# A change to a kernel

A Trainium2 kernel in raw Bass. Each change is traced through the code before it is run; then its result is given, and at the end why.

## The inputs

From the reference program:

~~~python
kernel_name = 'mk_cond_resid_d4_seqx_r4_20ee24'
~~~

The reference program's inputs, by name, type and shape:

~~~text
x: float32 [4, 512, 512]
cond_2048: float32 [4, 512]
L0_cond_W_emb: float32 [512, 1024]
L0_cond_b_emb: float32 [1024]
L0_cond_g_norm: float32 [512]
L0_cond_W_qkv: float32 [512, 1536]
L0_cond_g_q: float32 [32]
L0_cond_g_k: float32 [32]
L0_cond_W_out: float32 [512, 512]
L1_cond_W_ih: float32 [512, 1536]
L1_cond_W_hh: float32 [512, 1536]
L1_cond_b_ih: float32 [1536]
L1_cond_b_hh: float32 [1536]
L3_cond_b: float32 [512]
~~~

## The kernel

This version passes the check below. Parts that the changes do not touch are left out, as marked.

~~~python
import math
import concourse.bass as bass
from concourse import mybir
from contextlib import ExitStack
F32 = mybir.dt.float32
BF16 = mybir.dt.bfloat16
ALU = mybir.AluOpType
ACT = mybir.ActivationFunctionType
AX = mybir.AxisListType
B, T, D, HEADS = 4, 512, 512, 16
P = 128
C = D // P
NG = 4
DH = D // HEADS
TAPS = B
PAD = TAPS - 1
TP = T + PAD
TB = T // P
NI = C * B
EPS = 1e-6
NS = C * B
R_COND, R_GN, R_B3, R_BES, R_BEH, R_BN, R_GQ, R_GK, NR = 0, 4, 5, 6, 7, 8, 9, 10, 11
def build(nc, x, vec, w_emb, w_qk, w_v, w_out, w_rz, w_n, w_hh, b_rz, out):
    with ExitStack() as ctx:
        def sb(name, shape, dt=F32):
            return ctx.enter_context(nc.sbuf_tensor(name, shape, dt))
        def sem(name):
            return ctx.enter_context(nc.semaphore(name))
        ps = ctx.enter_context(nc.psum_tensor("ps", [P, 8 * 512], F32))
        bank = [ps[:, 512 * i:512 * i + 512] for i in range(8)]
        whh = sb("whh", [P, C, 3 * D])
        seq = sb("seq", [P, NI, TP])
        vecT = sb("vecT", [P, C, NR])
        ident = sb("ident", [P, P])
        arena = sb("arena", [P, 36608])
        def at(first, n):
            return arena[:, first:first + n]
        used = [0]
        def take(n):
            used[0] += n
            return at(used[0] - n, n)
# ... lines 42 to 55 left out
        NPT = 3
# ... lines 57 to 73 left out
        tap = sb("tap", [P, TAPS, NI])
        b3x = sb("b3x", [P, NI])
# ... lines 76 to 78 left out
        PQ, PK, SS, OB = 4, 5, 6, 7
# ... lines 80 to 100 left out
        SLOT, RING, HALF = 384, 16, 8
        ring = at(19456, RING * SLOT).rearrange("p (s n) -> p s n", s=RING)
        gi_d = nc.dram_tensor("gi_d", (T // 32, B, 32, 2 * NG, P), F32).ap()
# ... lines 104 to 108 left out
        UNIT = (("n", 0), ("n", 1), (0, 0), (0, 1), ("n", 2), (1, 0), (1, 1), ("n", 3), (2, 0), (2, 1))
        FINAL, LAST_N = (PQ, PK, 0, 1), (SS, OB, PQ, PK)
        def broadcast(v):
            return v.rearrange("(a n) -> a n", a=1).broadcast_to([P, v.shape[0]])
        def gate_of(c):
            return gi_n.rearrange("p (h b c) t -> p h c b t", h=2, c=2)[:, c // 2, c % 2]
        def load_ring(e, half, first, batches=B):
            slots = slice(HALF * half, HALF * half + HALF)
            for g in range(NG):
                e.dma_start(ring[32 * g:32 * g + batches, slots, 0:2 * P],
                            gi_d[first // 32, 0:batches, first % 32:first % 32 + HALF, 2 * g:2 * g + 2, :].rearrange("b t q n -> b t (q n)")
                            ).then_inc(s_ring[half], 16)
        seq2 = at(25600, NI * TP).rearrange("p (i t) -> p i t", i=NI)
        used[0] = 33840
        def tile(shape):
            v = take(math.prod(shape[1:]))
            if len(shape) == 2:
                return v
            if len(shape) == 3:
                return v.rearrange("p (a b) -> p a b", a=shape[1])
            return v.rearrange("p (a b c) -> p a b c", a=shape[1], b=shape[2])
        NH = NI // 2
        HS = 3 * NH
        hb = tile([P, 2, 2, HS + 1])
        trn = tile([P, 2, 2, P])
# ... lines 134 to 137 left out
        prd = tile([P, 8 * NI * 2 * TAPS])
        st = {n: sem(n) for n in ("s_clear", "s_open", "s_h", "s_rn", "s_z", "s_tr", "s_sig", "s_pre",
                                  "s_tanh", "s_seed_rn", "s_seed_z", "s_x3", "s_pool", "s_rzpart", "s_ataken", "s_npart", "s_nfree",
                                  "s_nseed", "s_npair")}
        s_kept = [sem("s_kept0"), sem("s_kept1")]
        s_apair = [sem("s_apair0"), sem("s_apair1")]
        RN, RZ, FA, FN = (0, 1), (2, 3), 4, 5
        N_CLEAR = 8
        def h_of(u, h):
            return hb[:, u, h, 0:HS].rearrange("p (i s) -> p i s", s=3)[:, :, 2]
        def first_rows(e, groups):
            e.wait_ge(g_take, len(UNIT) + 2)
            for g in groups:
                e.dma_start(ring[32 * g + B - 1:32 * g + B, :, 0:2 * P],
                            stg[B - 1][0:RING, 2 * P * g:2 * P * g + 2 * P]).then_inc(s_first, 16)
        def has_v(n):
            return n < 0 or (n % 4 >= 2 and n // 4 + 1 < B)
        def has_out(n):
            return n >= 4 and n % 4 < 2
        def v_of(n, i):
            return n // 4 + 1, 2 * (n % 2) + i
        def out_of(n, i):
            return n // 4 - 1, 2 * (n % 2) + i
        def has_x(n):
            return n in (1, 5, 9)
        with nc.Block() as block:
            @block.sync
            def _(e):
                for c in range(0, 2):
                    e.dma_start(seq_cb[:, c, 0, PAD:TP], x[:, c, 0, :]).then_inc(l_x0[c], 16)
                e.dma_start(vecT[:].rearrange("p c r -> p (c r)"), vec).then_inc(l_vec, 16)
                e.wait_ge(l_emb[1], 16)
                for c in range(2):
                    e.dma_start(wqk[:, c].rearrange("p s k n -> p (s k n)"), w_qk[:, c, :]).then_inc(l_qk[c], 16)
                e.dma_start(wv.rearrange("p k n -> p (k n)"), w_v).then_inc(l_v, 16)
                for c in range(2, C):
                    e.dma_start(wqk[:, c].rearrange("p s k n -> p (s k n)"), w_qk[:, c, :]).then_inc(l_qk[c], 16)
                e.dma_start(seq_cb[:, :, 1, PAD:TP], x[:, :, 1, :]).then_inc(l_x[0], 16)
                e.dma_start(wout.rearrange("p k n -> p (k n)"), w_out).then_inc(l_out, 16)
                for b in range(2, B):
                    e.dma_start(seq_cb[:, :, b, PAD:TP], x[:, :, b, :]).then_inc(l_x[b - 1], 16)
                e.dma_start(whh[:].rearrange("p k n -> p (k n)"), w_hh).then_inc(s_whh, 16)
                e.wait_ge(p_v, TB * B)
                e.dma_start(w_all[:, 8 * D:12 * D], w_n).then_inc(s_wn, 16)
                for s in range(2):
                    e.wait_ge(p_proj[s], NS)
                e.dma_start(w_all[:, 0:8 * D], w_rz).then_inc(s_wih, 16)
                for s in range(2):
                    e.wait_ge(d_n[s], NS)
                e.dma_start(bias_rz, broadcast(b_rz[0:2 * D])).then_inc(g_bias, 16)
                e.dma_start(bias_hh, broadcast(b_rz[2 * D:4 * D])).then_inc(g_bias, 16)
                for b in range(B - 1):
                    e.wait_ge(g_take, UNIT.index((b, 1)) + 1)
                    for q in range(P // 32):
                        e.dma_start(gi_d[q, b].rearrange("t j n -> t (j n)"), stg[b][32 * q:32 * q + 32]).then_inc(g_store[b], 16)
                e.wait_ge(g_clear, 1)
                for g in range(NG):
                    v = b_rz[4 * D + P * g:4 * D + P * g + P]
                    e.dma_start(ring[32 * g:32 * g + B, :, 2 * P:SLOT],
                                v.rearrange("(a s n) -> a s n", a=1, s=1).broadcast_to([B, RING, P])).then_inc(s_bhn, 16)
                for b in range(B - 1):
                    e.wait_ge(g_store[b], P // 32 * 16)
                for half in range(2):
                    load_ring(e, half, HALF * half, B - 1)
                e.wait_ge(s_bhn, NG * 16)
                e.wait_ge(s_whh, 16)
                first_rows(e, (0, 1))
            @block.gpsimd
            def _(e):
                def wait(sem_, n):
                    e.wait_ge(sem_, n)
                    e.sem_inc(s_apart, 1)
                def add_shift(b):
                    for c in range(C):
                        wait(d_xn, C * b + c + 1)
                        e.tensor_scalar(xnT[:, c], xnT[:, c], modT[:, 1, c, b:b + 1], 0.0, ALU.add, ALU.add
                                        ).then_inc(g_xn, 1)
                def add_first(n):
                    wait(a_exp, 8 * n + 4)
                    if n:
                        wait(p_sum, n)
                    e.tensor_tensor(acc, pT[:, (4 * n) % NPT], pT[:, (4 * n + 1) % NPT], ALU.add).then_inc(g_acc, 1)
                def add_third(n):
                    wait(g_acc, 3 * n + 1)
                    wait(a_exp, 8 * n + 6)
                    e.tensor_tensor(acc, acc, pT[:, (4 * n + 2) % NPT], ALU.add).then_inc(g_acc, 1)
                def add_last(n):
                    wait(g_acc, 3 * n + 2)
                    wait(a_exp, 8 * n + 8)
                    e.tensor_tensor(acc, acc, pT[:, (4 * n + 3) % NPT], ALU.add).then_inc(g_acc, 1)
                e.memset(ident[:], 0.0).then_inc(g_const, 1)
                wait(g_const, 1)
                e.affine_select(out=ident[:], in_=ident[:], compare_op=ALU.not_equal, fill=1.0, base=0,
                                pattern=[[-1, P]], channel_multiplier=1).then_inc(g_const, 1)
                e.memset(seq[:, :, 0:PAD], 0.0).then_inc(g_const, 1)
                for n in range(NS):
                    add_first(n)
                    if has_x(n):
                        add_shift(n // 4 + 1)
                    add_third(n)
                    if n + 1 < NS:
                        add_last(n)
            @block.scalar
            def _(e):
                def squares_x(b):
                    if b:
                        e.wait_ge(l_x[b - 1], 16)
                        e.wait_ge(p_xs, C * b)
                    for c in range(C):
                        if b == 0:
                            e.wait_ge(l_x0[c], 16)
                        e.activation(xsq[:, c], seq_cb[:, c, b, PAD:TP], ACT.Square).then_inc(a_xsq, 1)
                def rms_x(b):
                    e.wait_ge(p_xs, C * b + C)
                    if b:
                        e.wait_ge(d_xn, C * b)
                    e.activation(rxb, bank[SS], ACT.Ln, bias=eps[:], scale=1.0 / D).then_inc(a_rx, 1)
                    e.wait_ge(a_rx, 2 * b + 1)
                    e.activation(rxb, rxb, ACT.Exp, scale=-0.5).then_inc(a_rx, 1)
                def keep(s, n):
                    e.wait_ge(p_proj[s], n + 1)
                    if n:
                        e.wait_ge(d_n[s], n)
                    e.activation(raw[:, s], bank[PQ + s], ACT.Copy).then_inc(a_raw[s], 1)
                    if n:
                        e.wait_ge(p_norm[s], n)
                    e.activation(sqb[:, s], bank[PQ + s], ACT.Square).then_inc(a_sq[s], 1)
                def rms(s, n):
                    e.wait_ge(p_norm[s], n + 1)
                    e.activation(rnb[:, s], bank[SS], ACT.Ln, bias=eps[:], scale=1.0 / DH).then_inc(a_ln[s], 1)
                    e.wait_ge(a_ln[s], n + 1)
                    e.activation(rnb[:, s], rnb[:, s], ACT.Exp, scale=-0.5).then_inc(a_rn[s], 1)
                def values(n, i):
                    b, t = v_of(n, i)
                    e.wait_ge(p_v, TB * b + t + 1)
                    if b >= 2:
                        e.wait_ge(p_pv, 4 * C * (b - 1))
                    e.activation(v_nat[:, b % 2, t], bank[PQ + i], ACT.Copy).then_inc(a_v, 1)
                def tops(n):
                    e.wait_ge(p_top, n + 1)
                    e.activation(mT[:], bank[SS], ACT.Copy).then_inc(a_top, 1)
                def exponentials(n, j):
                    i = 4 * n + j
                    if i >= NPT:
                        e.wait_ge(p_pv, i - NPT + 1)
                        m, k = divmod(i - NPT, 4)
                        e.wait_ge(g_acc, 3 * m + max(k, 1))
                    for h in range(2):
                        e.wait_ge(p_st, 2 * i + h + 1)
                        e.activation(pT[:, i % NPT, 2 * h:2 * h + 2].rearrange("p g t -> p (g t)"),
                                     ps[:, 1024 * h:1024 * h + 1024], ACT.Exp).then_inc(a_exp, 1)
                def invert(n):
                    e.wait_ge(p_sum, n + 1)
                    if n:
                        e.wait_ge(d_o, n)
                    e.activation(rsum, bank[SS], ACT.Ln).then_inc(a_lsum, 1)
                    e.wait_ge(a_lsum, n + 1)
                    e.activation(rsum, rsum, ACT.Exp, scale=-1.0).then_inc(a_rsum, 1)
                for c in range(2, C):
                    e.dma_start(seq_cb[:, c, 0, PAD:TP], x[:, c, 0, :]).then_inc(l_x0[c], 16)
                for k in range(C):
                    e.dma_start(wemb[:, k].rearrange("p q G n -> p (q G n)"), w_emb[:, 2 * D * k:2 * D * k + 2 * D]
# ... lines 300 to 355 left out
            def _(e):
                def scale_x(b):
                    e.wait_ge(a_rx, 2 * b + 2)
                    if b:
                        for s in range(2):
                            e.wait_ge(p_proj[s], C * b)
                        e.wait_ge(p_v, TB * b)
                    for c in range(C):
                        e.scalar_tensor_tensor(xnT[:, c], seq_cb[:, c, b, PAD:TP], modT[:, 0, c, b:b + 1], rxb,
                                               ALU.mult, ALU.mult).then_inc(d_xn, 1)
                def norm(s, n):
                    g = (gqs[:], vecT[:, 0, R_GK:R_GK + 1])[s]
                    e.wait_ge(a_rn[s], n + 1)
                    if n >= 3:
                        e.wait_ge(p_st, 8 * (n - 3) + 8)
                    e.scalar_tensor_tensor((qT, kT)[s][:, n % 3], raw[:, s], g, rnb[:, s], ALU.mult, ALU.mult
                                           ).then_inc(d_n[s], 1)
                def maxima(n, j):
                    e.wait_ge(p_s, 4 * n + j + 1)
                    for h in range(2):
                        e.tensor_reduce(top[:, n % 2, NG * j + 2 * h:NG * j + 2 * h + 2],
                                        ps[:, 1024 * h:1024 * h + 1024].rearrange("p (g n) -> p g n", g=2),
                                        AX.X, ALU.max).then_inc(d_max, 1)
                def split(n):
                    m = top[:, n % 2].rearrange("p (t g) -> p t g", t=TB)
                    th = top_h[:].rearrange("p t (g i) -> p t g i", g=NG)
                    e.wait_ge(d_max, 8 * n + 8)
                    if n:
                        e.wait_ge(p_top, n)
                    e.tensor_scalar(th[:, :, :, 0], m, -1.0, None, ALU.mult).then_inc(d_hi, 1)
                    e.wait_ge(d_hi, n + 1)
                    e.scalar_tensor_tensor(th[:, :, :, 1], m, -1.0, th[:, :, :, 0], ALU.mult, ALU.subtract
                                           ).then_inc(d_top, 1)
                def heads_out(n):
                    b, c = divmod(n, C)
                    e.wait_ge(a_rsum, n + 1)
                    if b >= 2:
                        e.wait_ge(p_out, C * (b - 1))
                    e.tensor_tensor(oT[:, b % 2, c], bank[OB], rsum, ALU.mult).then_inc(d_o, 1)
                def add_out(n, i):
                    b, c = out_of(n, i)
                    e.wait_ge(p_out, C * b + c + 1)
                    e.tensor_tensor(seq_cb[:, c, b, PAD:TP], seq_cb[:, c, b, PAD:TP], bank[PQ + i], ALU.add
                                    ).then_inc(d_out, 1)
                def take(u):
# ... lines 401 to 405 left out
                    else:
                        if b == 2 and q == 0:
                            e.wait_ge(g_store[0], P // 32 * 16)
                        part = slice(D * q, D * q + D)
                        e.tensor_tensor(stg[b][:, part], bank[PQ + u % 2], bias_rz[:, part], ALU.add).then_inc(g_take, 1)
                def sum_biases():
                    e.wait_ge(g_bias, 32)
                    e.tensor_tensor(bias_rz, bias_rz, bias_hh, ALU.add).then_inc(g_sum, 1)
                    e.wait_ge(g_sum, 1)
                k = d_const
# ... lines 416 to 427 left out
                e.wait_ge(l_vec, 16)
                e.tensor_scalar(gqs[:], vecT[:, 0, R_GQ:R_GQ + 1], float(DH) ** -0.5, None, ALU.mult).then_inc(k, 1)
                e.wait_ge(p_emb, 1)
                e.transpose(sT[:], bank[PQ][:, 0:256].rearrange("p (q c i) -> p q c i", q=2, c=C)).then_inc(d_turn, 1)
# ... lines 432 to 436 left out
                e.scalar_tensor_tensor(modT[:, 0], modT[:, 0], 1.0, vecT[:, :, R_GN:R_GN + 1].broadcast_to([P, C, B]),
                                       ALU.add, ALU.mult).then_inc(d_mod, 1)
                e.wait_ge(d_mod, 3)
                scale_x(0)
# ... lines 441 to 450 left out
                for c in range(C):
                    d = wout[:, c, P * c:P * c + P]
                    e.tensor_tensor(d, d, ident[:], ALU.add).then_inc(d_wout, 1)
                for c in range(C):
                    items = slice(B * c, B * c + B)
# ... lines 456 to 510 left out
                for q in range(2):
                    part = slice(D * q, D * q + D)
                    e.wait_ge(g_last, q + 1)
                    e.tensor_tensor(stg[B - 1][:, part], bank[2 + q], bias_rz[:, part], ALU.add).then_inc(g_take, 1)
            @block.tensor
            def _(e):
                def product(dst, w, v, start, stop):
                    for g in range(NG):
                        rows = slice(32 * g, 32 * g + 32)
                        last = e.matmul(dst[rows], w[:, rows], v, start=start, stop=stop)
                    return last
                def sums_x(b):
                    if b == 0:
                        e.wait_ge(d_const, 4)
                    else:
                        e.wait_ge(a_top, 4 * (b - 1) + 2)
                    for k in range(C):
                        e.wait_ge(a_xsq, C * b + k + 1)
                        product(bank[SS], ones[:], xsq[:, k], k == 0, k == C - 1).then_inc(p_xs, 1)
# ... lines 530 to 546 left out
                def free(e, m, i, n):
                    if m >= -2 and has_v(m):
                        b, t = v_of(m, i)
                        e.wait_ge(a_v, TB * b + t + 1)
                    elif has_out(m):
                        b, c = out_of(m, i)
                        e.wait_ge(d_out, C * b + c + 1)
                    elif n >= 1:
                        e.wait_ge(a_sq[i], n)
                def norm(s, n):
# ... lines 557 to 566 left out
                    e.wait_ge(a_sq[s], n + 1)
                    product(bank[SS], onesb[:], sqb[:, s], True, True).then_inc(p_norm[s], 1)
                def value_tile(n, i, chunks):
                    b, t = v_of(n, i)
# ... lines 571 to 596 left out
                def tile_x(n, i, chunks):
                    if has_v(n):
                        value_tile(n, i, chunks)
                    elif has_out(n):
                        out_tile(n, i, chunks)
                def scores(n, j):
# ... lines 603 to 612 left out
                    last.then_inc(p_s, 1)
                def gates(first, last):
                    rows = slice(PAD, PAD + P)
                    for p in range(first, last):
# ... lines 617 to 631 left out
                        if k == C - 1:
                            done.then_inc(g_unit, 1)
                def out_last(c, chunks):
                    for k in chunks:
# ... lines 636 to 642 left out
                    if C - 1 in chunks:
                        done.then_inc(p_out, 1)
                def gates_last():
                    rows = slice(PAD, PAD + P)
                    for q in range(2):
                        for k in range(C):
                            if q == 0:
                                e.wait_ge(d_out, C * (B - 1) + k + 1)
                            done = product(bank[2 + q], seq[:, B * k + B - 1, rows], wrz[:, k, D * q:D * q + D], k == 0, k == C - 1)
                        done.then_inc(g_last, 1)
                    for c in range(C):
                        for k in range(C):
                            done = product(bank[LAST_N[c]][:, 0:P], wn[:, k, P * c:P * c + P], seq[:, B * k + B - 1, rows],
                                           k == 0, k == C - 1)
                        done.then_inc(g_n, 1)
                def turn_tops(n):
                    if n + 1 < NS:
                        e.wait_ge(a_ln[1], n + 2)
                    else:
                        e.wait_ge(a_lsum, n - 1)
                    e.wait_ge(d_top, n + 1)
                    for t in range(TB):
                        last = product(bank[SS][:, P * t:P * t + P], top_h[:, t], ident_h[:], True, True)
                    last.then_inc(p_top, 1)
# ... lines 667 to 695 left out
                def sums(n):
                    e.wait_ge(a_top, min(n + 2, NS))
                    if has_x(n + 1):
                        e.wait_ge(a_rx, 2 * ((n + 1) // 4 + 1) + 1)
                    e.wait_ge(g_acc, 3 * n + (3 if n + 1 < NS else 2))
                    terms = [acc] if n + 1 < NS else [acc, pT[:, (4 * n + 3) % NPT]]
                    for i, src in enumerate(terms):
# ... lines 703 to 706 left out
                def weigh_late(n, j):
                    if j >= 2:
                        weigh(n, j - 2)
                    elif n:
                        weigh(n - 1, j + 2)
                        if j:
                            sums(n - 1)
# ... lines 714 to 796 left out
        AW, NW = 114, 55
        CW = 2 * NW
        RZ_AT = [min(AW * j, 2 * D - AW) for j in range(-(-2 * D // AW))]
        N_AT = [min(a, T - NW) for a in range(P, T, NW)]
        RZ_BLOCKS = [(g, first) for g in range(P // 32, T // 32) for first in RZ_AT]
        N_BLOCKS = [(first, c, b) for first in N_AT for c in range(C) for b in (0, 2)]
        BODIES = 2 * len(N_BLOCKS)
        NRZ = len(RZ_BLOCKS)
        assert NRZ <= BODIES and 4 * BODIES <= T
        blk = tile([P, 2, AW])
        used[0] = 7168
        a_fixed = tile([P, C, P])
        a_moving = tile([P, C, AW])
        n_fixed = tile([P, 2, P])
        n_moving = tile([P, 2, CW])
        NB, POOL_OPS, END_OPS = 8, 7, 13
        wide = NB * NI
        s_store, s_end = sem("out_store"), sem("s_end")
        def conv_part(i):
            return prd[:, wide * i:wide * i + wide].rearrange("p (i s) -> p i s", s=NB)
        def along(v):
            return v.rearrange("p (i s) -> p i s", s=1).broadcast_to([P, NI, NB])
        def conv_product(e, src, k, t):
            return e.tensor_tensor(conv_part(k), along(tap[:, k]), src[:, :, bass.ds(t + k, NB)], ALU.mult)
        def conv_halves(e):
            return e.tensor_tensor(prd[:, 4 * wide:6 * wide], prd[:, 0:2 * wide], prd[:, 2 * wide:4 * wide], ALU.add)
        stores = [(P * i, P, 4 * j, 4) for i in range(TB - 1) for j in range(4)]
        stores += [(T - P, 64, 0, NI), (T - 64, 32, 0, NI), (T - 32, 32, 0, NI)]
        def store(e, first, n, item, items):
            if first + n < T:
                e.wait_ge(st["s_pool"], POOL_OPS * ((first + n) // NB))
            else:
                e.wait_ge(s_end, END_OPS)
            e.dma_start(out[:, item:item + items, first:first + n], seq[:, item:item + items, first:first + n]).then_inc(s_store, 16)
        with nc.Block() as block:
            @block.sync
            def _(e):
                def bring_rz(q, v):
                    if q >= NRZ:
                        e.sem_inc(s_apair[v], 32)
                        return
                    g, first = RZ_BLOCKS[q]
                    ks = slice(2 * v, 2 * v + 2)
                    if first == 0:
                        e.dma_start(a_fixed[:, ks, :].rearrange("p k (b t) -> p (k b) t", b=B),
                                    seq[:, 2 * B * v:2 * B * v + 2 * B, PAD + 32 * g:PAD + 32 * g + 32]).then_inc(s_apair[v], 16)
                    else:
                        e.sem_inc(s_apair[v], 16)
                    e.dma_start(a_moving[:, ks, :], wrz[:, ks, first:first + AW]).then_inc(s_apair[v], 16)
                def bring_n(r):
                    first, c, b = N_BLOCKS[r // 2]
                    e.dma_start(n_fixed, wn[:, 2 * (r % 2):2 * (r % 2) + 2, P * c:P * c + P]).then_inc(st["s_npair"], 16)
                    for i in range(2):
                        e.dma_start(n_moving[:, i].rearrange("p (b t) -> p b t", b=2),
                                    seq_cb[:, 2 * (r % 2) + i, b:b + 2, PAD + first:PAD + first + NW]).then_inc(st["s_npair"], 16)
                def keep(q):
                    e.wait_ge(st["s_ataken"], q + 2)
                    g, first = RZ_BLOCKS[q]
                    skip = RZ_AT[-2] + AW - first if first == RZ_AT[-1] else 0
                    rows = gi_d[g].rearrange("b t j n -> (b t) (j n)")
                    e.dma_start(rows[:, first + skip:first + AW], blk[:, q % 2, skip:AW]).then_inc(s_kept[q % 2], 16)
                def next_half(first):
                    if first % 32 == 0 and first >= P:
                        done = len(RZ_AT) * (first // 32 - P // 32 + 1)
                        for i in range(2):
                            e.wait_ge(s_kept[i], 16 * (1 + (done + 1 - i) // 2))
                    e.wait_ge(st["s_seed_z"], 2 * (first - HALF))
                    load_ring(e, first // HALF % 2, first)
                for i in range(2):
# ... lines 866 to 891 left out
                    store(e, *s)
                e.wait_ge(s_store, 16 * len(stores))
            @block.vector
            def _(e):
                def step(t, u):
                    def count(v):
                        return v if isinstance(v, int) else e.snap(v)
                    half = (count(2 * t + 1), count(2 * t + 2))
                    h4 = count(2 * t + 4)
                    now = count(t + PAD)
                    def turn_rn(h):
                        e.wait_ge(st["s_rn"], half[h])
                        e.transpose(trn[:, h].rearrange("p q (i c s) -> p q c i s", c=2, s=2)[:, :, :, :, 0],
                                    bank[RN[h]][:, 0:P].rearrange("p (q c i) -> p q c i", q=2, c=2)
                                    ).then_inc(st["s_tr"], 1)
                    def turn_z(h):
                        e.wait_ge(st["s_z"], half[h])
                        e.transpose(trz[:, h].rearrange("p (i c) -> p c i", c=2),
                                    bank[RZ[h]][:, 0:64].rearrange("p (c i) -> p c i", c=2)
                                    ).then_inc(st["s_tr"], 1)
                    def scan_n(h):
                        e.wait_ge(st["s_sig"], half[h])
                        e.tensor_tensor_scan(pre[:, h], r_d0[:, h], trn[:, h, 1, 0:2 * NH], 0.0,
                                             ALU.mult, ALU.add).then_inc(st["s_pre"], 1)
                    def scan_h(h):
                        e.wait_ge(st["s_tanh"], half[h])
                        e.tensor_tensor_scan(hb[:, 1 - u, h, 0:HS], z_d0[:, h], hb[:, u, h, 1:HS + 1], 0.0,
                                             ALU.mult, ALU.add).then_inc(st["s_h"], 1)
                    turn_rn(0)
                    turn_z(0)
                    scan_n(0)
                    turn_rn(1)
                    scan_h(0)
                    turn_z(1)
                    scan_n(1)
                    scan_h(1)
                    e.wait_ge(st["s_h"], h4)
                    x_now = seq[:, :, bass.ds(now, 1)].rearrange("p (h c b) t -> p h c (b t)", h=2, c=2)
                    e.tensor_tensor(x_now, x_now,
                                    hb[:, 1 - u, :, 0:HS].rearrange("p h (b c s) -> p h c b s", c=2, s=3)[:, :, :, :, 2],
                                    ALU.add).then_inc(st["s_x3"], 1)
                def take_rz(q):
                    e.wait_ge(st["s_rzpart"], 2 * q + 2)
                    if q >= NRZ:
                        e.sem_inc(st["s_ataken"], 1)
                        return
                    first = RZ_BLOCKS[q][1]
                    e.wait_ge(s_kept[q % 2], 16 * (1 + q // 2))
                    e.tensor_tensor(blk[:, q % 2], bank[FA][:, 0:AW], bias_rz[:, first:first + AW], ALU.add
                                    ).then_inc(st["s_ataken"], 1)
                def seed_n(r):
                    if r:
                        e.wait_ge(st["s_nfree"], r)
                    c = N_BLOCKS[r][1]
                    e.tensor_copy(bank[FN][:, 0:CW], vecT[:, c, R_BN:R_BN + 1].broadcast_to([P, CW])).then_inc(st["s_nseed"], 2)
                def take_n(r):
                    first, c, b = N_BLOCKS[r]
                    e.wait_ge(st["s_npart"], 2 * r + 2)
                    e.tensor_copy(gate_of(c)[:, b:b + 2, first:first + NW], bank[FN][:, 0:CW].rearrange("p (b t) -> p b t", b=2)
                                  ).then_inc(st["s_nfree"], 1)
# ... lines 952 to 959 left out
                            seed_n(q // 2)
                        if v == 2:
                            take_rz(q)
                        if v == 3 and q % 2 == 1:
                            take_n(q // 2)
                with e.Fori(2 * BODIES, T // 2) as it:
                    for v in range(2):
                        step(it * 2 + v, v)
                t, done = T - NB, s_end
                e.wait_ge(st["s_pool"], POOL_OPS * (T // NB - 1))
                e.wait_ge(st["s_x3"], T)
                for k in range(TAPS):
                    conv_product(e, seq, k, t).then_inc(done, 1)
                e.wait_ge(done, 4)
                conv_halves(e).then_inc(done, 1)
                e.wait_ge(done, 5)
                e.tensor_tensor(seq2[:, :, t + PAD:T + PAD], conv_part(4), conv_part(5), ALU.add).then_inc(done, 1)
                e.wait_ge(done, 6)
                for k in range(TAPS):
                    conv_product(e, seq2, k, t).then_inc(done, 1)
                e.wait_ge(done, 10)
                conv_halves(e).then_inc(done, 1)
                e.wait_ge(done, 11)
                e.tensor_tensor(conv_part(6), conv_part(4), conv_part(5), ALU.add).then_inc(done, 1)
                e.wait_ge(done, 12)
                e.tensor_tensor(seq[:, :, t:T], conv_part(6), along(b3x[:]), ALU.add).then_inc(done, 1)
            @block.scalar
            def _(e):
                e.wait_ge(st["s_clear"], N_CLEAR)
                n_in = trn[:, :, 1, 0:2 * NH].rearrange("p h (i s) -> p h i s", s=2)[:, :, :, 1]
                def bring(t):
                    e.activation(n_in, gi_n[:, :, bass.ds(t, 1)].rearrange("p (h i) a -> p h (i a)", h=2), ACT.Copy)
                def seed_rn(h, s):
                    e.activation(bank[RN[h]][:, 0:P].rearrange("p (q n) -> p q n", q=2),
                                 at(19456 + SLOT * s + 64 * h, 512).rearrange("p (q w) -> p q w", q=2)[:, :, 0:64], ACT.Copy).then_inc(st["s_seed_rn"], 1)
                def seed_z(h, s):
                    e.activation(bank[RZ[h]][:, 0:64], ring[:, s, P + 64 * h:P + 64 * h + 64], ACT.Copy
                                 ).then_inc(st["s_seed_z"], 1)
                e.wait_ge(s_ring[0], 16 * NG)
                e.wait_ge(s_first, 16 * NG)
                for h in range(2):
                    seed_rn(h, 0)
                for h in range(2):
                    seed_z(h, 0)
                bring(0)
                with e.Fori(0, T // RING) as it:
                    for v in range(RING):
                        u = v % 2
                        t = it * RING + v
                        s = (v + 1) % RING
                        half = (e.snap(2 * t + 1), e.snap(2 * t + 2))
                        turned = [e.snap(4 * t + i) for i in (1, 2, 3, 4)]
                        following = e.snap(t + 1)
                        def reset(h):
                            e.wait_ge(st["s_tr"], turned[2 * h])
                            e.activation(r_d0[:, h].rearrange("p (i s) -> p i s", s=2)[:, :, 1],
                                         trn[:, h, 0, 0:2 * NH].rearrange("p (i s) -> p i s", s=2)[:, :, 0],
                                         ACT.Sigmoid).then_inc(st["s_sig"], 1)
                        def update(h):
                            e.wait_ge(st["s_tr"], turned[2 * h + 1])
                            e.activation(z_d0[:, h].rearrange("p (i s) -> p i s", s=3)[:, :, 2], trz[:, h, 0:NH],
                                         ACT.Sigmoid)
                        def new(h):
                            e.wait_ge(st["s_pre"], half[h])
                            e.activation(hb[:, u, h, 1:HS + 1].rearrange("p (i s) -> p i s", s=3)[:, :, 0:3:2],
                                         pre[:, h].rearrange("p (i s) -> p i s", s=2)[:, :, 1:2].broadcast_to([P, NH, 2]),
                                         ACT.Tanh).then_inc(st["s_tanh"], 1)
                        if s % HALF == 0:
                            e.wait_ge(s_ring[s // HALF], (it + (1 if s else 2)) * (16 * NG))
                        reset(0)
                        seed_rn(0, s)
                        update(0)
                        new(0)
                        reset(1)
                        seed_rn(1, s)
                        update(1)
                        new(1)
                        seed_z(0, s)
                        seed_z(1, s)
                        bring(following)
            @block.tensor
            def _(e):
                wv = whh[:].rearrange("p c (q G n) -> p c q G n", q=3, G=NG)
                def step(t, u):
                    half = (e.snap(2 * t + 1), e.snap(2 * t + 2))
                    def products(dst, gates, h, k2):
                        n = len(range(3)[gates]) * 64
                        for k in (2 * k2, 2 * k2 + 1):
                            hv = h_of(u, k // 2).rearrange("p (b c) -> p b c", c=2)[:, :, k % 2]
                            for G in range(NG):
                                last = e.matmul(bank[dst[h]][32 * G:32 * G + B, 0:n], hv,
                                                wv[:, k, gates, G, 64 * h:64 * h + 64],
                                                start=False, stop=k2 == 1 and k == C - 1, skip_group_check=True)
                        return last
                    rn, z = slice(0, 3, 2), slice(1, 2)
                    e.wait_ge(st["s_h"], half[0])
                    e.wait_ge(st["s_seed_rn"], half[0])
                    products(RN, rn, 0, 0)
                    e.wait_ge(st["s_seed_rn"], half[1])
                    products(RN, rn, 1, 0)
                    e.wait_ge(st["s_h"], half[1])
                    products(RN, rn, 0, 1).then_inc(st["s_rn"], 1)
                    e.wait_ge(st["s_seed_z"], half[0])
                    products(RZ, z, 0, 0)
                    products(RZ, z, 0, 1).then_inc(st["s_z"], 1)
                    products(RN, rn, 1, 1).then_inc(st["s_rn"], 1)
                    e.wait_ge(st["s_seed_z"], half[1])
                    products(RZ, z, 1, 0)
                    products(RZ, z, 1, 1).then_inc(st["s_z"], 1)
                def part_rz(v, q):
                    if v == 0:
                        e.wait_ge(st["s_ataken"], e.snap(q + 1))
                    e.wait_ge(s_apair[v], e.snap(q * 32 + 32))
                    for k in (2 * v, 2 * v + 1):
                        for g in range(NG):
                            rows = slice(32 * g, 32 * g + 32)
                            last = e.matmul(bank[FA][rows, 0:AW], a_fixed[:, k, rows], a_moving[:, k, :],
                                            start=k == 0, stop=k == C - 1)
                    last.then_inc(st["s_rzpart"], 1)
                def part_n(q):
                    e.wait_ge(st["s_nseed"], e.snap(q + 1))
                    e.wait_ge(st["s_npair"], e.snap(q * 48 + 48))
                    for k in range(2):
                        for g in range(NG):
                            rows = slice(32 * g, 32 * g + 32)
                            last = e.matmul(bank[FN][rows, 0:CW], n_fixed[:, k, rows], n_moving[:, k, :],
                                            start=False, stop=k == 1, skip_group_check=True)
                    last.then_inc(st["s_npart"], 1)
                e.wait_ge(st["s_clear"], N_CLEAR)
                with e.Fori(0, BODIES) as it:
                    for v in range(4):
                        step(it * 4 + v, v % 2)
                        if v < 2:
                            part_rz(v, it)
                        elif v == 2:
                            part_n(it)
                with e.Fori(2 * BODIES, T // 2) as it:
                    for v in range(2):
                        step(it * 2 + v, v)
            @block.gpsimd
            def _(e):
                e.wait_ge(st["s_clear"], N_CLEAR)
                s = st["s_pool"]
                def wait(sem_, n):
                    e.wait_ge(sem_, n)
                    e.sem_inc(s_apart, 1)
                with e.Fori(0, T // NB - 1) as it:
                    t = e.snap(it * NB)
                    def let_in(m):
                        wait(st["s_x3"], it * NB + NB + m)
                    let_in(0)
                    conv_product(e, seq, 0, t)
                    conv_product(e, seq, 1, t)
                    let_in(1)
                    conv_product(e, seq, 2, t)
                    conv_product(e, seq, 3, t).then_inc(s, 1)
                    let_in(2)
                    wait(s, it * POOL_OPS + 1)
                    conv_halves(e).then_inc(s, 1)
                    let_in(3)
                    wait(s, it * POOL_OPS + 2)
                    e.tensor_tensor(seq2[:, :, bass.ds(it * NB + PAD, NB)], conv_part(4), conv_part(5), ALU.add).then_inc(s, 1)
                    wait(s, it * POOL_OPS + 3)
                    conv_product(e, seq2, 0, t)
                    let_in(4)
                    conv_product(e, seq2, 1, t)
                    conv_product(e, seq2, 2, t)
                    let_in(5)
                    conv_product(e, seq2, 3, t).then_inc(s, 1)
                    let_in(6)
                    wait(s, it * POOL_OPS + 4)
                    conv_halves(e).then_inc(s, 1)
                    let_in(7)
                    wait(s, it * POOL_OPS + 5)
                    e.tensor_tensor(conv_part(6), conv_part(4), conv_part(5), ALU.add).then_inc(s, 1)
                    wait(s, it * POOL_OPS + 6)
                    e.tensor_tensor(seq[:, :, bass.ds(t, NB)], conv_part(6), along(b3x[:]), ALU.add).then_inc(s, 1)
                    wait(s, it * POOL_OPS + 7)
_INS = ['x', 'cond_2048', 'L0_cond_W_emb', 'L0_cond_b_emb', 'L0_cond_g_norm', 'L0_cond_W_qkv', 'L0_cond_g_q',
        'L0_cond_g_k', 'L0_cond_W_out', 'L1_cond_W_ih', 'L1_cond_W_hh', 'L1_cond_b_ih', 'L1_cond_b_hh', 'L3_cond_b']
def kernel(**inputs):
    import numpy as np
    import concourse.bacc as bacc
    from concourse.bass_utils import run_bass_kernel_spmd
    x, cond, W_emb, b_emb, g_norm, W_qkv, g_q, g_k, W_out, W_ih, W_hh, b_ih, b_hh, b3 = [np.asarray(inputs[n]) for n in _INS]
    def rows(w):
        return w.reshape(C, P, -1).transpose(1, 0, 2)
    def by_group(w):
        return w.reshape(-1, w.shape[-1] // D, C, NG, DH).transpose(0, 1, 3, 2, 4).reshape(w.shape)
    def rz_blocks(w):
        return by_group(w).reshape(-1, 2, NG, P).transpose(0, 2, 1, 3).reshape(w.shape)
    def by_feature(v):
        return v.reshape(C, P).T
    def by_head(g):
        return np.broadcast_to(np.tile(g, NG)[:, None], (P, C))
    columns = [by_feature(cond[b]) for b in range(B)] + [by_feature(g_norm), by_feature(b3)]
    columns += [by_feature(b_emb[0:D]), by_feature(b_emb[D:2 * D]), by_feature(b_ih[2 * D:3 * D])]
    columns += [by_head(g_q), by_head(g_k)]
    qk = rows(W_qkv[:, 0:2 * D]).reshape(P, C, 2, C, P).transpose(0, 3, 2, 1, 4)
    laid = {
        "x": x.transpose(2, 0, 1).reshape(C, P, B, T).transpose(1, 0, 2, 3),
        "vec": np.stack(columns, axis=2).reshape(P, C * NR),
        "w_emb": rows(by_group(W_emb)).reshape(P, -1),
        "w_qk": qk.reshape(P, C, -1),
        "w_v": rows(W_qkv[:, 2 * D:3 * D]).reshape(P, -1),
        "w_out": rows(W_out).reshape(P, -1),
        "w_rz": rows(rz_blocks(W_ih[:, 0:2 * D])).reshape(P, -1),
        "w_n": rows(W_ih[:, 2 * D:3 * D]).reshape(P, -1),
        "w_hh": rows(by_group(W_hh)).reshape(P, -1),
        "b_rz": np.concatenate([rz_blocks(b_ih[None, 0:2 * D]), rz_blocks(b_hh[None, 0:2 * D]), by_group(b_hh[None, 2 * D:3 * D])],
                               axis=1)[0],
    }
    nc = bacc.Bacc("TRN2", target_bir_lowering=False, num_devices=1)
    arrays, args = {}, []
    for name, a in laid.items():
        a = np.ascontiguousarray(a)
        arrays[f"in_{name}"] = a
        args.append(nc.dram_tensor(f"in_{name}", a.shape, mybir.dt.from_np(a.dtype), kind="ExternalInput").ap())
    args.append(nc.dram_tensor("out_0", (P, NI, T), F32, kind="ExternalOutput").ap())
    build(nc, *args)
    r = run_bass_kernel_spmd(nc, [arrays], core_ids=[0])
    return r.results[0]["out_0"].reshape(P, C, B, T).transpose(2, 3, 1, 0).reshape(B, T, D)
~~~

## The check

Each version is built for the chip and then run in the instruction-level simulator with its race detector on. The run must end, and the outputs must be finite and agree with the reference within bounds. A version can fail by a data race, a semaphore race, a deadlock, NaN or inf, wrong values, a read of memory that it has not written, or a refusal by the build. The simulator fills memory that was never written with NaN and refuses most reads of bytes that still belong to an earlier tile.

## Change 1, to the kernel above

~~~diff
--- before.py
+++ after.py
@@ -809,24 +809,26 @@
         a_moving = tile([P, C, AW])
         n_fixed = tile([P, 2, P])
         n_moving = tile([P, 2, CW])
-        NB, POOL_OPS, END_OPS = 8, 7, 13
+        NB, POOL_OPS, END_OPS = 8, 8, 15
         wide = NB * NI
         s_store, s_end = sem("out_store"), sem("s_end")
-        def conv_part(i):
-            return prd[:, wide * i:wide * i + wide].rearrange("p (i s) -> p i s", s=NB)
+        ended = at(6144, 6 * wide)
+        def conv_part(i, held=prd):
+            return held[:, wide * i:wide * i + wide].rearrange("p (i s) -> p i s", s=NB)
         def along(v):
             return v.rearrange("p (i s) -> p i s", s=1).broadcast_to([P, NI, NB])
-        def conv_product(e, src, k, t):
-            return e.tensor_tensor(conv_part(k), along(tap[:, k]), src[:, :, bass.ds(t + k, NB)], ALU.mult)
-        def conv_halves(e):
-            return e.tensor_tensor(prd[:, 4 * wide:6 * wide], prd[:, 0:2 * wide], prd[:, 2 * wide:4 * wide], ALU.add)
+        def conv_product(e, src, k, t, held=prd):
+            return e.tensor_tensor(conv_part(k, held), along(tap[:, k]), src[:, :, bass.ds(t + k, NB)], ALU.mult)
+        def conv_add(e, dst, a, b, held=prd):
+            return e.tensor_tensor(conv_part(dst, held), conv_part(a, held), conv_part(b, held), ALU.add)
         stores = [(P * i, P, 4 * j, 4) for i in range(TB - 1) for j in range(4)]
         stores += [(T - P, 64, 0, NI), (T - 64, 32, 0, NI), (T - 32, 32, 0, NI)]
         def store(e, first, n, item, items):
             if first + n < T:
-                e.wait_ge(st["s_pool"], POOL_OPS * ((first + n) // NB))
+                e.wait_ge(st["s_pool"], POOL_OPS * ((first + n) // NB) + 2)
             else:
                 e.wait_ge(s_end, END_OPS)
+                e.wait_ge(st["s_pool"], POOL_OPS * (T // NB - 1) + 2)
             e.dma_start(out[:, item:item + items, first:first + n], seq[:, item:item + items, first:first + n]).then_inc(s_store, 16)
         with nc.Block() as block:
             @block.sync
@@ -898,18 +900,21 @@
                         return v if isinstance(v, int) else e.snap(v)
                     half = (count(2 * t + 1), count(2 * t + 2))
                     h4 = count(2 * t + 4)
+                    n_at = (count(6 * t + 2), count(6 * t + 5))
                     now = count(t + PAD)
                     def turn_rn(h):
                         e.wait_ge(st["s_rn"], half[h])
-                        e.transpose(trn[:, h].rearrange("p q (i c s) -> p q c i s", c=2, s=2)[:, :, :, :, 0],
-                                    bank[RN[h]][:, 0:P].rearrange("p (q c i) -> p q c i", q=2, c=2)
-                                    ).then_inc(st["s_tr"], 1)
+                        for q in range(2):
+                            e.transpose(trn[:, h, q].rearrange("p (i c s) -> p c i s", c=2, s=2)[:, :, :, 0],
+                                        bank[RN[h]][:, 64 * q:64 * q + 64].rearrange("p (c i) -> p c i", c=2)
+                                        ).then_inc(st["s_tr"], 1)
                     def turn_z(h):
                         e.wait_ge(st["s_z"], half[h])
                         e.transpose(trz[:, h].rearrange("p (i c) -> p c i", c=2),
                                     bank[RZ[h]][:, 0:64].rearrange("p (c i) -> p c i", c=2)
                                     ).then_inc(st["s_tr"], 1)
                     def scan_n(h):
+                        e.wait_ge(st["s_tr"], n_at[h])
                         e.wait_ge(st["s_sig"], half[h])
                         e.tensor_tensor_scan(pre[:, h], r_d0[:, h], trn[:, h, 1, 0:2 * NH], 0.0,
                                              ALU.mult, ALU.add).then_inc(st["s_pre"], 1)
@@ -966,23 +971,24 @@
                     for v in range(2):
                         step(it * 2 + v, v)
                 t, done = T - NB, s_end
-                e.wait_ge(st["s_pool"], POOL_OPS * (T // NB - 1))
+                e.wait_ge(st["s_pool"], POOL_OPS * (T // NB - 2) + 5)
                 e.wait_ge(st["s_x3"], T)
-                for k in range(TAPS):
-                    conv_product(e, seq, k, t).then_inc(done, 1)
-                e.wait_ge(done, 4)
-                conv_halves(e).then_inc(done, 1)
-                e.wait_ge(done, 5)
-                e.tensor_tensor(seq2[:, :, t + PAD:T + PAD], conv_part(4), conv_part(5), ALU.add).then_inc(done, 1)
-                e.wait_ge(done, 6)
-                for k in range(TAPS):
-                    conv_product(e, seq2, k, t).then_inc(done, 1)
-                e.wait_ge(done, 10)
-                conv_halves(e).then_inc(done, 1)
-                e.wait_ge(done, 11)
-                e.tensor_tensor(conv_part(6), conv_part(4), conv_part(5), ALU.add).then_inc(done, 1)
-                e.wait_ge(done, 12)
-                e.tensor_tensor(seq[:, :, t:T], conv_part(6), along(b3x[:]), ALU.add).then_inc(done, 1)
+                for src in (seq, seq2):
+                    n = 0 if src is seq else 7
+                    for k in range(TAPS):
+                        conv_product(e, src, k, t, ended).then_inc(done, 1)
+                    e.wait_ge(done, n + 2)
+                    conv_add(e, 4, 0, 1, ended).then_inc(done, 1)
+                    e.wait_ge(done, n + 4)
+                    conv_add(e, 5, 2, 3, ended).then_inc(done, 1)
+                    e.wait_ge(done, n + 6)
+                    if src is seq:
+                        e.tensor_tensor(seq2[:, :, t + PAD:T + PAD], conv_part(4, ended), conv_part(5, ended), ALU.add).then_inc(done, 1)
+                        e.wait_ge(done, n + 7)
+                    else:
+                        conv_add(e, 4, 4, 5, ended).then_inc(done, 1)
+                        e.wait_ge(done, n + 7)
+                        e.tensor_tensor(seq[:, :, t:T], conv_part(4, ended), along(b3x[:]), ALU.add).then_inc(done, 1)
             @block.scalar
             def _(e):
                 e.wait_ge(st["s_clear"], N_CLEAR)
@@ -1008,15 +1014,15 @@
                         t = it * RING + v
                         s = (v + 1) % RING
                         half = (e.snap(2 * t + 1), e.snap(2 * t + 2))
-                        turned = [e.snap(4 * t + i) for i in (1, 2, 3, 4)]
+                        turned = [e.snap(6 * t + i) for i in range(1, 7)]
                         following = e.snap(t + 1)
                         def reset(h):
-                            e.wait_ge(st["s_tr"], turned[2 * h])
+                            e.wait_ge(st["s_tr"], turned[3 * h])
                             e.activation(r_d0[:, h].rearrange("p (i s) -> p i s", s=2)[:, :, 1],
                                          trn[:, h, 0, 0:2 * NH].rearrange("p (i s) -> p i s", s=2)[:, :, 0],
                                          ACT.Sigmoid).then_inc(st["s_sig"], 1)
                         def update(h):
-                            e.wait_ge(st["s_tr"], turned[2 * h + 1])
+                            e.wait_ge(st["s_tr"], turned[3 * h + 2])
                             e.activation(z_d0[:, h].rearrange("p (i s) -> p i s", s=3)[:, :, 2], trz[:, h, 0:NH],
                                          ACT.Sigmoid)
                         def new(h):
@@ -1027,10 +1033,12 @@
                         if s % HALF == 0:
                             e.wait_ge(s_ring[s // HALF], (it + (1 if s else 2)) * (16 * NG))
                         reset(0)
+                        e.wait_ge(st["s_tr"], turned[1])
                         seed_rn(0, s)
                         update(0)
                         new(0)
                         reset(1)
+                        e.wait_ge(st["s_tr"], turned[4])
                         seed_rn(1, s)
                         update(1)
                         new(1)
@@ -1103,38 +1111,54 @@
                 def wait(sem_, n):
                     e.wait_ge(sem_, n)
                     e.sem_inc(s_apart, 1)
-                with e.Fori(0, T // NB - 1) as it:
-                    t = e.snap(it * NB)
+                def batch(it, t, finish):
                     def let_in(m):
                         wait(st["s_x3"], it * NB + NB + m)
+                    def made(n):
+                        wait(s, it * POOL_OPS + n)
                     let_in(0)
-                    conv_product(e, seq, 0, t)
-                    conv_product(e, seq, 1, t)
+                    if finish:
+                        made(0)
+                        conv_add(e, 6, 6, 7)
+                    conv_product(e, seq, 0, t).then_inc(s, 1)
                     let_in(1)
+                    if finish:
+                        made(1)
+                        e.tensor_tensor(seq[:, :, bass.ds(t - NB, NB)], conv_part(6), conv_part(3), ALU.add)
+                    conv_product(e, seq, 1, t).then_inc(s, 1)
+                    let_in(2)
+                    made(2)
                     conv_product(e, seq, 2, t)
                     conv_product(e, seq, 3, t).then_inc(s, 1)
-                    let_in(2)
-                    wait(s, it * POOL_OPS + 1)
-                    conv_halves(e).then_inc(s, 1)
                     let_in(3)
-                    wait(s, it * POOL_OPS + 2)
-                    e.tensor_tensor(seq2[:, :, bass.ds(it * NB + PAD, NB)], conv_part(4), conv_part(5), ALU.add).then_inc(s, 1)
-                    wait(s, it * POOL_OPS + 3)
+                    made(3)
+                    conv_add(e, 4, 0, 1)
+                    conv_add(e, 5, 2, 3).then_inc(s, 1)
+                    let_in(4)
+                    made(4)
+                    e.tensor_tensor(seq2[:, :, bass.ds(t + PAD, NB)], conv_part(4), conv_part(5), ALU.add).then_inc(s, 1)
+                    let_in(5)
+                    made(5)
                     conv_product(e, seq2, 0, t)
-                    let_in(4)
-                    conv_product(e, seq2, 1, t)
+                    conv_product(e, seq2, 1, t).then_inc(s, 1)
+                    let_in(6)
+                    made(6)
                     conv_product(e, seq2, 2, t)
-                    let_in(5)
-                    conv_product(e, seq2, 3, t).then_inc(s, 1)
-                    let_in(6)
-                    wait(s, it * POOL_OPS + 4)
-                    conv_halves(e).then_inc(s, 1)
+                    e.tensor_tensor(conv_part(6), conv_part(0), along(b3x[:]), ALU.add).then_inc(s, 1)
                     let_in(7)
-                    wait(s, it * POOL_OPS + 5)
-                    e.tensor_tensor(conv_part(6), conv_part(4), conv_part(5), ALU.add).then_inc(s, 1)
-                    wait(s, it * POOL_OPS + 6)
-                    e.tensor_tensor(seq[:, :, bass.ds(t, NB)], conv_part(6), along(b3x[:]), ALU.add).then_inc(s, 1)
-                    wait(s, it * POOL_OPS + 7)
+                    made(7)
+                    conv_product(e, seq2, 3, t)
+                    conv_add(e, 7, 1, 2).then_inc(s, 1)
+                batch(0, 0, False)
+                with e.Fori(1, T // NB - 1) as it:
+                    batch(it, e.snap(it * NB), True)
+                n = POOL_OPS * (T // NB - 1)
+                wait(st["s_x3"], T)
+                wait(s, n)
+                conv_add(e, 6, 6, 7).then_inc(s, 1)
+                wait(s, n + 1)
+                e.tensor_tensor(seq[:, :, T - 2 * NB:T - NB], conv_part(6), conv_part(3), ALU.add).then_inc(s, 1)
+                wait(s, n + 2)
 _INS = ['x', 'cond_2048', 'L0_cond_W_emb', 'L0_cond_b_emb', 'L0_cond_g_norm', 'L0_cond_W_qkv', 'L0_cond_g_q',
         'L0_cond_g_k', 'L0_cond_W_out', 'L1_cond_W_ih', 'L1_cond_W_hh', 'L1_cond_b_ih', 'L1_cond_b_hh', 'L3_cond_b']
 def kernel(**inputs):
~~~

### Trace

1. Hunks in order.
 - Constants: `POOL_OPS` 7→8, `END_OPS` 13→15; new `ended = at(6144, 6 * wide)`; `conv_part`/`conv_product` take `held`; `conv_halves` becomes `conv_add`; `store` waits for `s_pool` +2, and the last store also for the Pool tail.
 - Vector `step`: `turn_rn` becomes two transposes, so `s_tr` counts 6 a step; `scan_n` waits at `n_at`.
 - Vector tail: begins at an earlier `s_pool` value, works in `ended`, counts `s_end` to 15.
 - Scalar: `turned` has six values; a wait before each `seed_rn`.
 - Pool: `batch` with deferred finish, first batch peeled, tail after the loop; touches `prd` parts 0..7, `seq`, `seq2`.

2. Sizes. `wide` = 8·16 = 128. `prd` holds 8·16·2·4 = 1024 floats, so parts 0..7 fit exactly (part 7 is 896..1023). `ended` is 768 floats, arena 6144..6911, parts 0..5; the Vector tail uses 0..5 only. The default `held=prd` is evaluated after `prd` exists.

3. What lives at 6144? `w_all` is 12·D = 6144 wide, and `a_fixed` starts at 7168, which leaves a gap of 1024, the width of `bias_rz`. The placement lines are left out. If it is `bias_rz`, its printed reader in this block is `take_rz`, on Vector, before the last Vector loop; the tail then overwrites it after 512 steps and the `s_x3` wait. The tiles from 7168 run up to 8612, above `ended`. Every part of `ended` is written by a product or add before it is read, so no unwritten read arises there.

4. `s_tr` per step, Vector order: `turn_rn(0)` 6t+1 and 6t+2, `turn_z(0)` 6t+3, `turn_rn(1)` 6t+4 and 6t+5, `turn_z(1)` 6t+6. For t = 0: `reset(0)` waits 1 (r half, q=0), `seed_rn(0)` waits 2, `update(0)` waits 3; half 1 waits 4, 5, 6. At t = 511: 3067..3072. `seed_rn` overwrites all 128 columns of the RN bank and now waits for both transposes, so no Scalar write meets a Vector read of that bank. Tensor still waits for `s_seed_rn`.

5. Does `scan_n` see the n half? `s_sig` now proves only q=0, but `e.wait_ge(st["s_tr"], n_at[h])` with 6t+2 or 6t+5 covers q=1. It is issued after its own transposes, so it cannot block itself. Closed.

6. Transpose shapes. `trn[:, h, q]` is 128 wide; "(i c s)" with c=2, s=2 gives i=32, and the slice s=0 is [P, 2, 32]. The source of 64 columns gives [P, 2, 32]. This is the form `turn_z` has: two 32-wide blocks in a row. Bytes are the same as before per q.

7. Pool batch, count from 8·it. Increments: product 0 →1, product 1 →2, product 3 →3, add into 5 →4, `seq2` →5, second product 1 →6, add into 6 →7, add into 7 →8. Eight, matching `POOL_OPS`. Batch 0 gives 8; it = 62 ends at 504 = 8·63.

8. RAW in a batch. `made(3)` precedes adds 0+1 and 2+3; `made(4)` precedes the `seq2` add; `made(5)` precedes reads of `seq2`; `made(6)` covers part 0 for `conv_part(6)`; `made(7)` covers parts 1 and 2 for part 7. In the next batch `made(0)` covers 6, 7 and 3; `made(1)` comes after product 0, which follows the in-place add into 6 on the same queue. The Trainium skill says each Q7 core finishes its own share before starting the next instruction, with completion when all cores are done, so product 0's completion covers that add.

9. WAR. Could product 3 overwrite part 3 before the finishing add reads it? The finish is issued before product 1, whose increment reaches 2, and `made(2)` stands before product 3. Part 6 is rewritten only after `made(6)`. Part 7's reader is done by then; parts 0 and 1 are rewritten after `made(5)`, their reader being covered by 4. All have a closing wait.

10. Arithmetic: part 6 = p0 + b3, part 7 = p1 + p2, then 6+7+3 = all four products plus bias. The finish writes `seq` columns t−8..t−1 in batch it: batch 1 writes 0..7, batch 62 writes 488..495, the tail 496..503. Products of batch it read t..t+10, so nothing needed is destroyed; batch it−1's reads of t−8..t+2 finished at 3 of that batch. `let_in(0)` demands 8it+8 steps, covering column 8it+10. `let_in(7)` at it = 62 asks 511; the tail asks 512. Reachable.

11. Vector tail: waits 8·62+5 = 501, Pool's last `seq2` write (columns 499..506) done and its `seq` reads done at 499. Vector reads `seq` 504..514 and `seq2` 504..514, writes `seq2` 507..514 and `seq` 504..511. Pool still reads `seq2` 496..506 and writes `seq` 488..503 at most: disjoint. Scratch is apart too.

12. `s_end`: products 1..4, wait 2, add 5, wait 4, add 6, wait 6, `seq2` 7, wait 7; products 8..11, wait 9, add 12, wait 11, add 13, wait 13, add 14, wait 14, final 15 = `END_OPS`. Parts 0..3 are reused only after the wait for 6. The second `conv_add(e, 4, 4, 5, ended)` is in place on identical bytes.

13. Stores. End 128: wait 8·16+2 = 130; batch 16's finish of 120..127 precedes product 1's increment to 130. End 480: wait 482, in batch 60. The last: `s_end` 15 and `s_pool` 506, which the tail reaches (505, 506).

14. Could the later store wait block Sync's ring loads? End 128 previously needed 135 steps, now 137 from `let_in(1)`. The interleaving lies in the left-out Sync lines, so this cannot be settled; only a placement tight to two steps would stall.

15. Weighing. Every printed count matches and each reuse of a part has its wait. `batch(0, 0, False)` uses plain ints as the Vector tail does, and `t - NB` starts at 0 for it = 1. The riskiest new access is the finish's read of part 3 before product 3 rewrites it, closed by `made(2)`; remaining doubt is in the unseen placement at 6144 and the unseen store order. The forecast is a pass.

Verdict before the run: it passes the check (chance of passing: 85 in 100).

### Result

The version passed the check. It also gave the right result on a Trainium2 chip.

## Why change 1 passed

A near version failed with a data race:

~~~text
RaceCondition: Single-core race (core 0)
WRITE(arena) without proper synchronization with prior op READ(arena) which is Pool instruction #1008, but this WRITE is only synchronized with Pool instructions through #1004.
Prior Instruction I-18985 :  PL TensorTensor out=[dt.float32@arena_set+35460:[[36608, 128], [1, 128]]] in=[dt.float32@arena_set+34692:[[36608, 128], [1, 128]], dt.float32@b3x_set:[[16, 128], [1, 16], [0, 8]]] op=AluOpType.add  update:S[s_pool]++1
[cut]
~~~

From that version to this one:

~~~diff
--- before.py
+++ after.py
@@ -813,12 +813,13 @@
         wide = NB * NI
         s_store, s_end = sem("out_store"), sem("s_end")
-        def conv_part(i):
-            return prd[:, wide * i:wide * i + wide].rearrange("p (i s) -> p i s", s=NB)
+        ended = at(6144, 6 * wide)
+        def conv_part(i, held=prd):
+            return held[:, wide * i:wide * i + wide].rearrange("p (i s) -> p i s", s=NB)
         def along(v):
             return v.rearrange("p (i s) -> p i s", s=1).broadcast_to([P, NI, NB])
-        def conv_product(e, src, k, t):
-            return e.tensor_tensor(conv_part(k), along(tap[:, k]), src[:, :, bass.ds(t + k, NB)], ALU.mult)
-        def conv_add(e, dst, a, b):
-            return e.tensor_tensor(conv_part(dst), conv_part(a), conv_part(b), ALU.add)
+        def conv_product(e, src, k, t, held=prd):
+            return e.tensor_tensor(conv_part(k, held), along(tap[:, k]), src[:, :, bass.ds(t + k, NB)], ALU.mult)
+        def conv_add(e, dst, a, b, held=prd):
+            return e.tensor_tensor(conv_part(dst, held), conv_part(a, held), conv_part(b, held), ALU.add)
         stores = [(P * i, P, 4 * j, 4) for i in range(TB - 1) for j in range(4)]
         stores += [(T - P, 64, 0, NI), (T - 64, 32, 0, NI), (T - 32, 32, 0, NI)]
@@ -976,17 +977,17 @@
                     n = 0 if src is seq else 7
                     for k in range(TAPS):
-                        conv_product(e, src, k, t).then_inc(done, 1)
+                        conv_product(e, src, k, t, ended).then_inc(done, 1)
                     e.wait_ge(done, n + 2)
-                    conv_add(e, 4, 0, 1).then_inc(done, 1)
+                    conv_add(e, 4, 0, 1, ended).then_inc(done, 1)
                     e.wait_ge(done, n + 4)
-                    conv_add(e, 5, 2, 3).then_inc(done, 1)
+                    conv_add(e, 5, 2, 3, ended).then_inc(done, 1)
                     e.wait_ge(done, n + 6)
                     if src is seq:
-                        e.tensor_tensor(seq2[:, :, t + PAD:T + PAD], conv_part(4), conv_part(5), ALU.add).then_inc(done, 1)
+                        e.tensor_tensor(seq2[:, :, t + PAD:T + PAD], conv_part(4, ended), conv_part(5, ended), ALU.add).then_inc(done, 1)
                         e.wait_ge(done, n + 7)
                     else:
-                        conv_add(e, 4, 4, 5).then_inc(done, 1)
+                        conv_add(e, 4, 4, 5, ended).then_inc(done, 1)
                         e.wait_ge(done, n + 7)
-                        e.tensor_tensor(seq[:, :, t:T], conv_part(4), along(b3x[:]), ALU.add).then_inc(done, 1)
+                        e.tensor_tensor(seq[:, :, t:T], conv_part(4, ended), along(b3x[:]), ALU.add).then_inc(done, 1)
             @block.scalar
             def _(e):
~~~

The place that could most easily have broken is the Vector tail. It now starts at `e.wait_ge(st["s_pool"], POOL_OPS * (T // NB - 2) + 5)`, which is 8·62 + 5 = 501: Pool's last `seq2` add in batch 62. After that point Pool still runs the `seq2` products and the adds into parts 6 and 7. `ended = at(6144, 6 * wide)` keeps the tail's scratch out of `prd`.

The near version used `prd` for both. Its message names Pool #1008 as the reader: the input at 34692 and the output at 35460 lie 768 floats apart, six parts of 128, and the other input is `b3x`. That is `e.tensor_tensor(conv_part(6), conv_part(0), along(b3x[:]), ALU.add)`, the seventh increment. The write is ordered only through #1004. Counting back over the three `seq2` products, that is the `seq2` add, the fifth increment. The writer is cut off; likely it is the tail's first `conv_product` into part 0.

The rule comes from the message: a wait orders a write only after the Pool instructions that its count covers. Moving the tail's parts removes the shared bytes, so the early start needs no further wait. The version is right in the simulator and on the chip.

The trace in hindsight. The forecast was right. Step 11 decided it: it found the tail starting at 501 while Pool still works, and closed the scratch with "Scratch is apart too", leaning on step 3's placement of `ended`. It did not spell out that Pool still reads part 0 there, and step 15 ranked another access, part 3, as riskiest.

The recounts hold: 3067..3072 for the last step, 504 after batch 62, 506 at Pool's end, `s_end` 15, 8612 for the tiles. 

Step 3 guessed at `bias_rz` from the gap, and step 14 rested on left-out Sync lines. The pass settles both doubts in effect: no race or unwritten read arises at 6144, and the store waits do not stall the ring loads.

To carry over. When a change lets one engine start before another has finished its pipeline, list the scratch that the later instructions still read or write past the new semaphore value, and check that the early engine's scratch does not share those bytes.
